# A change to a kernel

A Trainium2 kernel in Tile. Each change is traced through the code before it is run; then its result is given, and at the end why.

## The inputs

From the reference program:

~~~python
kernel_name = 'mk_cond_seq_d1_seqx_r2_8a3083'
~~~

The reference program's inputs, by name, type and shape:

~~~text
x: float32 [2, 2048, 512]
cond_1024: float32 [2, 512]
L0_cond_g1: float32 [512]
L0_cond_g2: float32 [512]
L0_cond_w_qkv: float32 [512, 1536]
L0_cond_b_qkv: float32 [1536]
L0_cond_w_ao: float32 [512, 512]
L0_cond_b_ao: float32 [512]
L0_cond_w_fc: float32 [512, 4096]
L0_cond_b_fc: float32 [4096]
L0_cond_w_fo: float32 [2048, 512]
L0_cond_b_fo: float32 [512]
L0_cond_w_t1: float32 [512, 1024]
L0_cond_b_t1: float32 [1024]
L0_cond_w_t2: float32 [512, 2048]
L0_cond_b_t2: float32 [2048]
~~~

## The kernel

This version passes the check below.

~~~python
import math
from contextlib import ExitStack
import numpy as np
import concourse.bass as bass
import concourse.tile as tile
from concourse import mybir
from concourse.masks import make_identity
from concourse._compat import with_exitstack
F32 = mybir.dt.float32
AF = mybir.ActivationFunctionType
ALU = mybir.AluOpType
AX = mybir.AxisListType
PSUM = bass.MemoryType.PSUM
P = 128
B, T, D, H = 2, 2048, 512, 16
HD = D // H
DFF = 4 * D
EPS = float(np.finfo(np.float32).eps)
KC = D // P
TB = 512
NB = T // TB
NT = TB // P
NKT = T // P
NG = D // P
NF = DFF // P
C_BQK = 0
C_G1 = C_BQK + 2 * KC
C_G2 = C_G1 + KC
C_BT1 = C_G2 + KC
C_BT2 = C_BT1 + 2 * KC
C_BFC = C_BT2 + 4 * KC
C_COND = C_BFC + 2 * NF
NCOL = C_COND + B * KC
@with_exitstack
def tile_cond_block(
    ctx: ExitStack,
    tc: tile.TileContext,
    x: bass.AP,
    cols: bass.AP,
    rows: bass.AP,
    w_qkv: bass.AP,
    w_ao: bass.AP,
    w_fc: bass.AP,
    w_fo: bass.AP,
    w_t1: bass.AP,
    w_t2: bass.AP,
    cos_t: bass.AP,
    sin_t: bass.AP,
    rot: bass.AP,
    out: bass.AP,
):
    nc = tc.nc
    mm = nc.tensor.matmul
    const = ctx.enter_context(tc.tile_pool(name="const", bufs=1))
    xpool = ctx.enter_context(tc.tile_pool(name="xpool", bufs=NB))
    stat = ctx.enter_context(tc.tile_pool(name="stat", bufs=2))
    cv = const.tile([P, NCOL], F32, name="cv")
    nc.sync.dma_start(out=cv, in_=cols)
    ident = const.tile([P, P], F32, name="ident")
    make_identity(nc, ident)
    ones = const.tile([P, P], F32, name="ones")
    nc.vector.memset(ones, 1.0)
    epsc = const.tile([P, 1], F32, name="epsc")
    nc.vector.memset(epsc, EPS)
    mpad = []
    for i in range(2):
        m = const.tile([P, P], F32, name=f"mpad{i}")
        nc.vector.memset(m, 0.0)
        mpad.append(m)
    def load_x(b):
        tiles = []
        for j in range(NB):
            xt = xpool.tile([P, NT, D], F32, tag="x", name=f"x_{b}_{j}")
            nc.sync.dma_start(
                out=xt,
                in_=x[b, j * TB : (j + 1) * TB, :].rearrange("(t p) d -> p t d", p=P),
            )
            tiles.append(xt)
        return tiles
    gain = const.tile([P, 2, B, KC], F32, name="gain")
    shift = const.tile([P, 2, B, KC], F32, name="shift")
    with tc.tile_pool(name="tw", bufs=1) as tw, tc.tile_pool(
        name="tps", bufs=1, space=PSUM
    ) as tps:
        wt1 = tw.tile([P, KC, 2 * D], F32, name="wt1")
        nc.sync.dma_start(out=wt1, in_=w_t1.rearrange("(k p) n -> p k n", p=P))
        wt2 = []
        for i in range(4):
            w = tw.tile([P, KC, D], F32, name=f"wt2_{i}")
            nc.sync.dma_start(
                out=w,
                in_=w_t2[:, i * D : (i + 1) * D].rearrange("(k p) n -> p k n", p=P),
            )
            wt2.append(w)
        x_b = load_x(0)
        cond = cv[:, C_COND : C_COND + B * KC].rearrange("p (k b) -> p k b", b=B)
        ps1 = tps.tile([P, 2 * KC, B], F32, name="ps1")
        for n in range(2 * KC):
            for k in range(KC):
                mm(
                    ps1[:, n, :],
                    wt1[:, k, n * P : (n + 1) * P],
                    cond[:, k, :],
                    start=(k == 0),
                    stop=(k == KC - 1),
                )
        t1 = tw.tile([P, 2 * KC, B], F32, name="t1")
        nc.vector.tensor_tensor(
            t1,
            ps1,
            cv[:, C_BT1 : C_BT1 + 2 * KC].unsqueeze(2).to_broadcast([P, 2 * KC, B]),
            ALU.add,
        )
        sg1 = tw.tile([P, KC, B], F32, name="sg1")
        nc.scalar.activation(sg1, t1[:, KC:, :], AF.Sigmoid)
        nc.vector.tensor_tensor(sg1, sg1, t1[:, KC:, :], ALU.mult)
        nc.vector.tensor_tensor(sg1, sg1, t1[:, :KC, :], ALU.mult)
        ps2 = tps.tile([P, 4 * KC, B], F32, name="ps2")
        for n in range(4 * KC):
            for k in range(KC):
                mm(
                    ps2[:, n, :],
                    wt2[n // KC][:, k, (n % KC) * P : (n % KC + 1) * P],
                    sg1[:, k, :],
                    start=(k == 0),
                    stop=(k == KC - 1),
                )
        t2 = tw.tile([P, 4 * KC, B], F32, name="t2")
        nc.vector.tensor_tensor(
            t2,
            ps2,
            cv[:, C_BT2 : C_BT2 + 4 * KC].unsqueeze(2).to_broadcast([P, 4 * KC, B]),
            ALU.add,
        )
        for n in range(2):
            g = cv[:, C_G1 + n * KC : C_G1 + (n + 1) * KC]
            for b in range(B):
                nc.vector.tensor_copy(
                    shift[:, n, b, :], t2[:, 2 * n * KC : (2 * n + 1) * KC, b]
                )
                nc.vector.scalar_tensor_tensor(
                    gain[:, n, b, :],
                    t2[:, (2 * n + 1) * KC : (2 * n + 2) * KC, b],
                    1.0,
                    g,
                    ALU.add,
                    ALU.mult,
                )
    wao = const.tile([P, KC, D], F32, name="wao")
    brow = const.tile([P, 3, D], F32, name="brow")
    rotm = const.tile([P, P], F32, name="rotm")
    def mean_square(dst, src, pool, name):
        junk = pool.tile([P, D], F32, tag="xn", name=name)
        nc.scalar.activation(junk, src, AF.Square, accum_out=dst)
    def rstd_of(dst, ss):
        nc.scalar.activation(dst, ss, AF.Sqrt, bias=epsc, scale=1.0 / D)
        nc.vector.reciprocal(dst, dst)
    def modulate(hT, xt, t, rstd, n, b, pool, pspool, name):
        xn = pool.tile([P, D], F32, tag="xn", name=f"xn_{name}")
        nc.vector.tensor_scalar(xn, xt[:, t, :], rstd, None, ALU.mult)
        pt = pspool.tile([P, KC, P], F32, tag="tr", name=f"pt_{name}")
        for c in range(KC):
            nc.tensor.transpose(pt[:, c, :], xn[:, c * P : (c + 1) * P], ident)
        for c in range(KC):
            dst = hT[c][:, t * P : (t + 1) * P]
            if c % 2 == 0:
                nc.vector.tensor_scalar(
                    dst,
                    pt[:, c, :],
                    gain[:, n, b, c : c + 1],
                    shift[:, n, b, c : c + 1],
                    ALU.mult,
                    ALU.add,
                )
            else:
                nc.vector.tensor_scalar(
                    dst,
                    pt[:, c, :],
                    gain[:, n, b, c : c + 1],
                    shift[:, n, b, c : c + 1],
                    ALU.mult,
                    ALU.add,
                )
    for b in range(B):
        if b > 0:
            x_b = load_x(b)
        ss2 = stat.tile([P, NB * NT], F32, tag="ss2", name=f"ss2_{b}")
        with tc.tile_pool(name=f"qkv{b}", bufs=1) as qkvp:
            qT = [
                qkvp.tile([P, NG, TB], F32, name=f"qT_{b}_{j}") for j in range(NB)
            ]
            kT = [
                qkvp.tile([P, NG, TB], F32, name=f"kT_{b}_{j}") for j in range(NB)
            ]
            v = [qkvp.tile([P, NT, D], F32, name=f"v_{b}_{j}") for j in range(NB)]
            with tc.tile_pool(name=f"a1_{b}", bufs=1) as wp, tc.tile_pool(
                name=f"a2_{b}", bufs=2
            ) as ap, tc.tile_pool(name=f"a3_{b}", bufs=3) as ap3, tc.tile_pool(
                name=f"ah_{b}", bufs=6
            ) as hp, tc.tile_pool(name=f"aps_{b}", bufs=2, space=PSUM) as aps:
                wqkv = []
                for i in range(3):
                    w = wp.tile([P, KC, D], F32, name=f"wqkv_{b}_{i}")
                    nc.sync.dma_start(
                        out=w,
                        in_=w_qkv[:, i * D : (i + 1) * D].rearrange(
                            "(k p) n -> p k n", p=P
                        ),
                    )
                    wqkv.append(w)
                    if b == 0 and i == 0:
                        nc.sync.dma_start(out=rotm, in_=rot)
                        nc.sync.dma_start(out=brow, in_=rows.partition_broadcast(P))
                hTs, tabs, rstds = {}, {}, {}
                def start_block(j):
                    ct = ap.tile([P, TB], F32, tag="cos", name=f"cos_{b}_{j}")
                    nc.sync.dma_start(out=ct, in_=cos_t[:, j * TB : (j + 1) * TB])
                    st = ap.tile([P, TB], F32, tag="sin", name=f"sin_{b}_{j}")
                    nc.sync.dma_start(out=st, in_=sin_t[:, j * TB : (j + 1) * TB])
                    tabs[j] = (ct, st)
                    ss = stat.tile([P, NT], F32, tag="ss", name=f"ss_{b}_{j}")
                    for t in range(NT):
                        mean_square(
                            ss[:, t : t + 1], x_b[j][:, t, :], ap3, f"sq_{b}_{j}_{t}"
                        )
                    rstds[j] = stat.tile([P, NT], F32, tag="rs", name=f"rs_{b}_{j}")
                    rstd_of(rstds[j], ss)
                    hTs[j] = [
                        hp.tile([P, TB], F32, tag="hT", name=f"hT_{b}_{j}_{c}")
                        for c in range(KC)
                    ]
                def norm_tile(j, t):
                    modulate(
                        hTs[j],
                        x_b[j],
                        t,
                        rstds[j][:, t : t + 1],
                        0,
                        b,
                        ap3,
                        aps,
                        f"a_{b}_{j}_{t}",
                    )
                    nc.gpsimd.tensor_tensor(
                        x_b[j][:, t, :], x_b[j][:, t, :], brow[:, 1, :], ALU.add
                    )
                def rotate(j, n, qs):
                    ct, st = tabs[j]
                    pr = aps.tile([P, TB], F32, tag="pr", name=f"pr_{b}_{j}_{n}")
                    mm(pr, rotm, qs, start=True, stop=True)
                    tt = ap.tile([P, TB], F32, tag="tt", name=f"tt_{b}_{j}_{n}")
                    nc.vector.tensor_tensor(tt, pr, st, ALU.mult)
                    nc.gpsimd.tensor_tensor(qs, qs, ct, ALU.mult)
                    dst = (qT if n < NG else kT)[j][:, n % NG, :]
                    nc.vector.tensor_tensor(dst, qs, tt, ALU.add)
                start_block(0)
                for t in range(NT):
                    norm_tile(0, t)
                for j in range(NB):
                    hT = hTs[j]
                    pend = None
                    for n in range(2 * NG):
                        pq = aps.tile([P, TB], F32, tag="pq", name=f"pq_{b}_{j}_{n}")
                        for k in range(KC):
                            mm(
                                pq,
                                wqkv[n // NG][:, k, (n % NG) * P : (n % NG + 1) * P],
                                hT[k],
                                start=(k == 0),
                                stop=(k == KC - 1),
                            )
                        qs = ap3.tile([P, TB], F32, tag="qs", name=f"qs_{b}_{j}_{n}")
                        nc.scalar.activation(
                            qs, pq, AF.Identity, bias=cv[:, C_BQK + n : C_BQK + n + 1]
                        )
                        if pend is not None:
                            rotate(j, *pend)
                        pend = (n, qs)
                    for t in range(NT):
                        pv = aps.tile([P, D], F32, tag="pv", name=f"pv_{b}_{j}_{t}")
                        for k in range(KC):
                            mm(
                                pv,
                                hT[k][:, t * P : (t + 1) * P],
                                wqkv[2][:, k, :],
                                start=(k == 0),
                                stop=(k == KC - 1),
                            )
                        nc.vector.tensor_tensor(v[j][:, t, :], pv, brow[:, 0, :], ALU.add)
                        if t == 0:
                            rotate(j, *pend)
                            if j + 1 < NB:
                                start_block(j + 1)
                    if j + 1 < NB:
                        for t in range(NT):
                            norm_tile(j + 1, t)
            with tc.tile_pool(name=f"b2_{b}", bufs=2) as bp, tc.tile_pool(
                name=f"b4_{b}", bufs=4
            ) as bp4, tc.tile_pool(
                name=f"bsc_{b}", bufs=2, space=PSUM
            ) as psc, tc.tile_pool(
                name=f"bacc_{b}", bufs=1, space=PSUM
            ) as pacc:
                if b == 0:
                    nc.sync.dma_start(
                        out=wao, in_=w_ao.rearrange("(k p) n -> p k n", p=P)
                    )
                scale = 1.0 / math.sqrt(HD)
                blocks = [(qb, g) for qb in range(NB) for g in range(NG)]
                negms, attnTs = {}, {}
                def max_steps(qb, g):
                    nm = f"{b}_{qb}_{g}"
                    negm = bp.tile([P, TB], F32, tag="negm", name=f"negm_{nm}")
                    pm = bp.tile([P, NT, 4, NB], F32, tag="pm", name=f"pm_{nm}")
                    negms[qb, g] = negm
                    steps = []
                    def partial(qt, kb, half):
                        tiles = []
                        for j in (2 * half, 2 * half + 1):
                            r = slice(32 * j, 32 * j + 32)
                            pp = psc.tile([P, TB], F32, tag="p1", name=f"p1_{nm}_{qt}_{kb}_{j}")
                            mm(
                                pp,
                                qT[qb][r, g, qt * P : (qt + 1) * P],
                                kT[kb][r, g, :],
                                start=True,
                                stop=True,
                            )
                            tiles.append((j, pp))
                        for j, pp in tiles:
                            nc.vector.tensor_reduce(
                                pm[:, qt, j, kb : kb + 1], pp, AX.X, ALU.max
                            )
                        if kb == NB - 1 and half == 1:
                            nc.vector.tensor_reduce(
                                mpad[qt % 2].rearrange("p (j r) -> p j r", r=32)[:, :, 0],
                                pm[:, qt],
                                AX.X,
                                ALU.max,
                                negate=True,
                            )
                    def turn(qt):
                        pp = psc.tile([P, TB], F32, tag="p1", name=f"pt_{nm}_{qt}")
                        nc.tensor.transpose(pp[:, :P], mpad[qt % 2], ident)
                        nc.vector.tensor_copy(negm[:, qt * P : (qt + 1) * P], pp[:, :P])
                    for qt in range(NT):
                        for kb in range(NB):
                            for half in range(2):
                                steps.append(lambda a=(qt, kb, half): partial(*a))
                                if qt > 0 and kb == 0 and half == 1:
                                    steps.append(lambda q=qt - 1: turn(q))
                    steps.append(lambda: turn(NT - 1))
                    return steps
                def project(qb, t):
                    py = psc.tile([P, D], F32, tag="p1", name=f"py_{b}_{qb}_{t}")
                    for c in range(KC):
                        mm(
                            py,
                            attnTs[qb][:, c, t * P : (t + 1) * P],
                            wao[:, c, :],
                            start=(c == 0),
                            stop=(c == KC - 1),
                        )
                    xt = x_b[qb][:, t, :]
                    nc.vector.tensor_tensor(xt, py, xt, ALU.add)
                    i = qb * NT + t
                    mean_square(ss2[:, i : i + 1], xt, bp, f"sq2_{b}_{i}")
                def weigh(qb, g, kt, pts, acc):
                    po, psum = acc
                    for j in range(4):
                        h0 = (4 * g + j) * HD
                        mm(
                            po[32 * j : 32 * j + 32, :],
                            v[kt // NT][:, kt % NT, h0 : h0 + HD],
                            pts[j // 2][:, j % 2, :],
                            start=(kt == 0),
                            stop=(kt == NKT - 1),
                        )
                    for j in range(4):
                        mm(
                            psum[32 * j : 32 * j + 32, :],
                            ones[:, :32],
                            pts[j // 2][:, j % 2, :],
                            start=(kt == 0),
                            stop=(kt == NKT - 1),
                        )
                def finish(qb, g, acc):
                    po, psum = acc
                    nm = f"{b}_{qb}_{g}"
                    if g == 0:
                        attnTs[qb] = bp.tile(
                            [P, NG, TB], F32, tag="attnT", name=f"attnT_{b}_{qb}"
                        )
                    os = bp.tile([P, TB], F32, tag="os", name=f"os_{nm}")
                    rs = bp.tile([P, TB], F32, tag="rsum", name=f"rsum_{nm}")
                    nc.scalar.copy(os, po)
                    nc.vector.tensor_copy(rs, psum)
                    nc.vector.reciprocal(rs, rs)
                    nc.gpsimd.tensor_tensor(attnTs[qb][:, g, :], os, rs, ALU.mult)
                for s in max_steps(*blocks[0]):
                    s()
                last = None
                for i, (qb, g) in enumerate(blocks):
                    steps = max_steps(*blocks[i + 1]) if i + 1 < len(blocks) else []
                    if g == 0 and qb > 0:
                        steps += [lambda a=(qb - 1, t): project(*a) for t in range(NT)]
                    steps.reverse()
                    def step():
                        if steps:
                            steps.pop()()
                    nm = f"{b}_{qb}_{g}"
                    for kt in range(NKT):
                        if last is not None:
                            weigh(*last)
                            if kt == 0:
                                finish(last[0], last[1], last[4])
                        step()
                        if kt == 0:
                            acc = (
                                pacc.tile([P, TB], F32, tag="po", name=f"po_{nm}"),
                                pacc.tile([P, TB], F32, tag="psum", name=f"psum_{nm}"),
                            )
                        scs = [
                            psc.tile([P, 2, TB], F32, tag="sc", name=f"sc_{nm}_{kt}_{a}")
                            for a in range(2)
                        ]
                        kk = slice((kt % NT) * P, (kt % NT + 1) * P)
                        for j in range(4):
                            r = slice(32 * j, 32 * j + 32)
                            mm(
                                scs[j // 2][:, j % 2, :],
                                kT[kt // NT][r, g, kk],
                                qT[qb][r, g, :],
                                start=True,
                                stop=False,
                            )
                        step()
                        for j in range(4):
                            r = slice(32 * j, 32 * j + 1)
                            mm(
                                scs[j // 2][:, j % 2, :],
                                ones[r, :],
                                negms[qb, g][r, :],
                                start=False,
                                stop=True,
                            )
                        pts = []
                        for a in range(2):
                            pt = bp4.tile(
                                [P, 2, TB], F32, tag="pt", name=f"pt_{nm}_{kt}_{a}"
                            )
                            nc.scalar.activation(pt, scs[a], AF.Exp, scale=scale)
                            pts.append(pt)
                        step()
                        last = (qb, g, kt, pts, acc)
                    while steps:
                        step()
                weigh(*last)
                finish(last[0], last[1], last[4])
                for t in range(NT):
                    project(NB - 1, t)
        with tc.tile_pool(name=f"c1_{b}", bufs=1) as wp, tc.tile_pool(
            name=f"c2_{b}", bufs=2
        ) as cp, tc.tile_pool(name=f"c3_{b}", bufs=3) as cp3, tc.tile_pool(
            name=f"ch_{b}", bufs=6
        ) as hp, tc.tile_pool(name=f"cu_{b}", bufs=NF + 1) as up, tc.tile_pool(
            name=f"cps_{b}", bufs=2, space=PSUM
        ) as cps:
            wfc, wfo = {}, []
            for i in range(4):
                for i2 in (i, 4 + i):
                    w = wp.tile([P, KC, D], F32, name=f"wfc_{b}_{i2}")
                    nc.sync.dma_start(
                        out=w,
                        in_=w_fc[:, i2 * D : (i2 + 1) * D].rearrange(
                            "(k p) n -> p k n", p=P
                        ),
                    )
                    wfc[i2] = w
            for i in range(4):
                w = wp.tile([P, KC, D], F32, name=f"wfo_{b}_{i}")
                nc.sync.dma_start(
                    out=w,
                    in_=w_fo[i * D : (i + 1) * D, :].rearrange("(k p) n -> p k n", p=P),
                )
                wfo.append(w)
            rstd2 = stat.tile([P, NB * NT], F32, tag="rs2", name=f"rs2_{b}")
            rstd_of(rstd2, ss2)
            hTs = {}
            def norm_tile2(j, t):
                if t == 0:
                    hTs[j] = [
                        hp.tile([P, TB], F32, tag="hT", name=f"gT_{b}_{j}_{c}")
                        for c in range(KC)
                    ]
                i = j * NT + t
                modulate(
                    hTs[j], x_b[j], t, rstd2[:, i : i + 1], 1, b, cp3, cps, f"c_{b}_{i}"
                )
                nc.gpsimd.tensor_tensor(
                    x_b[j][:, t, :], x_b[j][:, t, :], brow[:, 2, :], ALU.add
                )
            for t in range(NT):
                norm_tile2(0, t)
            for j in range(NB):
                hT = hTs[j]
                us = []
                for f in range(NF):
                    pa = cps.tile([P, TB], F32, tag="pa", name=f"pa_{b}_{j}_{f}")
                    pg = cps.tile([P, TB], F32, tag="pg", name=f"pg_{b}_{j}_{f}")
                    for pd, w in ((pg, wfc[4 + f // 4]), (pa, wfc[f // 4])):
                        for k in range(KC):
                            mm(
                                pd,
                                w[:, k, (f % 4) * P : (f % 4 + 1) * P],
                                hT[k],
                                start=(k == 0),
                                stop=(k == KC - 1),
                            )
                    ba = cv[:, C_BFC + f : C_BFC + f + 1]
                    bg = cv[:, C_BFC + NF + f : C_BFC + NF + f + 1]
                    sg = cp.tile([P, TB], F32, tag="sg", name=f"sg_{b}_{j}_{f}")
                    nc.scalar.activation(sg, pg, AF.Sigmoid, bias=bg)
                    nc.vector.scalar_tensor_tensor(sg, pg, bg, sg, ALU.add, ALU.mult)
                    u = up.tile([P, TB], F32, tag="u", name=f"u_{b}_{j}_{f}")
                    nc.vector.scalar_tensor_tensor(u, pa, ba, sg, ALU.add, ALU.mult)
                    us.append(u)
                for t in range(NT):
                    po = cps.tile([P, D], F32, tag="tr", name=f"pf_{b}_{j}_{t}")
                    for f in range(NF):
                        mm(
                            po,
                            us[f][:, t * P : (t + 1) * P],
                            wfo[f // 4][:, f % 4, :],
                            start=(f == 0),
                            stop=(f == NF - 1),
                        )
                    nc.vector.tensor_tensor(
                        x_b[j][:, t, :], po, x_b[j][:, t, :], ALU.add
                    )
                    if j + 1 < NB:
                        norm_tile2(j + 1, t)
                nc.sync.dma_start(
                    out=out[b, j * TB : (j + 1) * TB, :].rearrange(
                        "(t p) d -> p t d", p=P
                    ),
                    in_=x_b[j],
                )
def _rope_tables():
    f32 = np.float32
    inv = f32(1.0) / np.power(f32(10000.0), np.arange(0, HD, 2, dtype=f32) / f32(HD))
    ang = np.arange(T, dtype=f32)[:, None] * inv[None, :].astype(f32)
    chan = (np.arange(P) % HD) // 2
    rot = np.zeros((P, P), f32)
    i = np.arange(0, P, 2)
    rot[i + 1, i] = -1.0
    rot[i, i + 1] = 1.0
    cos, sin = (np.ascontiguousarray(f(ang).astype(f32).T[chan]) for f in (np.cos, np.sin))
    return cos, sin, rot
def kernel(**inputs):
    import concourse.bacc as _bacc
    from concourse.bass_utils import run_bass_kernel_spmd as _run
    w = {k.removeprefix("L0_cond_"): np.ascontiguousarray(v) for k, v in inputs.items()}
    def chunks(v):
        return v.reshape(-1, P).T
    cond = w["cond_1024"].T.reshape(KC, P, B).transpose(1, 0, 2).reshape(P, KC * B)
    cols = np.concatenate(
        [
            chunks(w["b_qkv"][: 2 * D]),
            chunks(w["g1"]),
            chunks(w["g2"]),
            chunks(w["b_t1"]),
            chunks(w["b_t2"]),
            chunks(w["b_fc"]),
            cond,
        ],
        axis=1,
    )
    rows = np.stack([w["b_qkv"][2 * D :], w["b_ao"], w["b_fo"]])
    cos, sin, rot = _rope_tables()
    given = {
        "x": w["x"],
        "cols": cols,
        "rows": rows,
        "w_qkv": w["w_qkv"],
        "w_ao": w["w_ao"],
        "w_fc": w["w_fc"],
        "w_fo": w["w_fo"],
        "w_t1": w["w_t1"],
        "w_t2": w["w_t2"],
        "cos": cos,
        "sin": sin,
        "rot": rot,
    }
    nc = _bacc.Bacc("TRN2", target_bir_lowering=False, num_devices=1)
    arrays, args = {}, []
    for name, a in given.items():
        a = np.ascontiguousarray(a)
        arrays[f"in_{name}_dram"] = a
        args.append(
            nc.dram_tensor(
                f"in_{name}_dram", a.shape, mybir.dt.from_np(a.dtype), kind="ExternalInput"
            ).ap()
        )
    args.append(nc.dram_tensor("out_0_dram", (B, T, D), F32, kind="ExternalOutput").ap())
    with tile.TileContext(nc) as tc:
        tile_cond_block(tc, *args)
    r = _run(nc, [arrays], core_ids=[0])
    return r.results[0]["out_0_dram"]
~~~

## The check

Each version is built for the chip and then run in the instruction-level simulator with its race detector on. The run must end, and the outputs must be finite and agree with the reference within bounds. A version can fail by a data race, a semaphore race, a deadlock, NaN or inf, wrong values, a read of memory that it has not written, or a refusal by the build. The simulator fills memory that was never written with NaN and refuses most reads of bytes that still belong to an earlier tile. Tile gives a tile its slot at its first write; tiles of one tag take their slots in the order in which the code first writes them, while other ready work may be reordered; a deadlock over slots is found when the kernel is built.

## Change 1, to the kernel above

~~~diff
--- before.py
+++ after.py
@@ -52,31 +52,14 @@
     nc = tc.nc
     mm = nc.tensor.matmul
     const = ctx.enter_context(tc.tile_pool(name="const", bufs=1))
-    xpool = ctx.enter_context(tc.tile_pool(name="xpool", bufs=NB))
+    xq = ctx.enter_context(tc.tile_pool(name="xq", bufs=NB))
     stat = ctx.enter_context(tc.tile_pool(name="stat", bufs=2))
     cv = const.tile([P, NCOL], F32, name="cv")
     nc.sync.dma_start(out=cv, in_=cols)
     ident = const.tile([P, P], F32, name="ident")
     make_identity(nc, ident)
-    ones = const.tile([P, P], F32, name="ones")
-    nc.vector.memset(ones, 1.0)
     epsc = const.tile([P, 1], F32, name="epsc")
     nc.vector.memset(epsc, EPS)
-    mpad = []
-    for i in range(2):
-        m = const.tile([P, P], F32, name=f"mpad{i}")
-        nc.vector.memset(m, 0.0)
-        mpad.append(m)
-    def load_x(b):
-        tiles = []
-        for j in range(NB):
-            xt = xpool.tile([P, NT, D], F32, tag="x", name=f"x_{b}_{j}")
-            nc.sync.dma_start(
-                out=xt,
-                in_=x[b, j * TB : (j + 1) * TB, :].rearrange("(t p) d -> p t d", p=P),
-            )
-            tiles.append(xt)
-        return tiles
     gain = const.tile([P, 2, B, KC], F32, name="gain")
     shift = const.tile([P, 2, B, KC], F32, name="shift")
     with tc.tile_pool(name="tw", bufs=1) as tw, tc.tile_pool(
@@ -92,7 +75,6 @@
                 in_=w_t2[:, i * D : (i + 1) * D].rearrange("(k p) n -> p k n", p=P),
             )
             wt2.append(w)
-        x_b = load_x(0)
         cond = cv[:, C_COND : C_COND + B * KC].rearrange("p (k b) -> p k b", b=B)
         ps1 = tps.tile([P, 2 * KC, B], F32, name="ps1")
         for n in range(2 * KC):
@@ -163,31 +145,20 @@
             nc.tensor.transpose(pt[:, c, :], xn[:, c * P : (c + 1) * P], ident)
         for c in range(KC):
             dst = hT[c][:, t * P : (t + 1) * P]
-            if c % 2 == 0:
-                nc.vector.tensor_scalar(
-                    dst,
-                    pt[:, c, :],
-                    gain[:, n, b, c : c + 1],
-                    shift[:, n, b, c : c + 1],
-                    ALU.mult,
-                    ALU.add,
-                )
-            else:
-                nc.vector.tensor_scalar(
-                    dst,
-                    pt[:, c, :],
-                    gain[:, n, b, c : c + 1],
-                    shift[:, n, b, c : c + 1],
-                    ALU.mult,
-                    ALU.add,
-                )
+            nc.vector.tensor_scalar(
+                dst,
+                pt[:, c, :],
+                gain[:, n, b, c : c + 1],
+                shift[:, n, b, c : c + 1],
+                ALU.mult,
+                ALU.add,
+            )
     for b in range(B):
-        if b > 0:
-            x_b = load_x(b)
+        x1 = []
         ss2 = stat.tile([P, NB * NT], F32, tag="ss2", name=f"ss2_{b}")
         with tc.tile_pool(name=f"qkv{b}", bufs=1) as qkvp:
             qT = [
-                qkvp.tile([P, NG, TB], F32, name=f"qT_{b}_{j}") for j in range(NB)
+                xq.tile([P, NG, TB], F32, tag="xq", name=f"qT_{b}_{j}") for j in range(NB)
             ]
             kT = [
                 qkvp.tile([P, NG, TB], F32, name=f"kT_{b}_{j}") for j in range(NB)
@@ -211,8 +182,16 @@
                     if b == 0 and i == 0:
                         nc.sync.dma_start(out=rotm, in_=rot)
                         nc.sync.dma_start(out=brow, in_=rows.partition_broadcast(P))
-                hTs, tabs, rstds = {}, {}, {}
+                x_b, hTs, tabs, rstds = {}, {}, {}, {}
                 def start_block(j):
+                    xt = ap.tile([P, NT, D], F32, tag="x", name=f"x_{b}_{j}")
+                    nc.sync.dma_start(
+                        out=xt,
+                        in_=x[b, j * TB : (j + 1) * TB, :].rearrange(
+                            "(t p) d -> p t d", p=P
+                        ),
+                    )
+                    x_b[j] = xt
                     ct = ap.tile([P, TB], F32, tag="cos", name=f"cos_{b}_{j}")
                     nc.sync.dma_start(out=ct, in_=cos_t[:, j * TB : (j + 1) * TB])
                     st = ap.tile([P, TB], F32, tag="sin", name=f"sin_{b}_{j}")
@@ -240,9 +219,6 @@
                         ap3,
                         aps,
                         f"a_{b}_{j}_{t}",
-                    )
-                    nc.gpsimd.tensor_tensor(
-                        x_b[j][:, t, :], x_b[j][:, t, :], brow[:, 1, :], ALU.add
                     )
                 def rotate(j, n, qs):
                     ct, st = tabs[j]
@@ -294,171 +270,165 @@
                     if j + 1 < NB:
                         for t in range(NT):
                             norm_tile(j + 1, t)
-            with tc.tile_pool(name=f"b2_{b}", bufs=2) as bp, tc.tile_pool(
+            with tc.tile_pool(name=f"bs_{b}", bufs=8) as bs, tc.tile_pool(
                 name=f"b4_{b}", bufs=4
-            ) as bp4, tc.tile_pool(
-                name=f"bsc_{b}", bufs=2, space=PSUM
-            ) as psc, tc.tile_pool(
-                name=f"bacc_{b}", bufs=1, space=PSUM
-            ) as pacc:
+            ) as bp4, tc.tile_pool(name=f"b2_{b}", bufs=2) as bp, tc.tile_pool(
+                name=f"bps4_{b}", bufs=4, space=PSUM
+            ) as ps4, tc.tile_pool(
+                name=f"bps2_{b}", bufs=2, space=PSUM
+            ) as ps2, tc.tile_pool(
+                name=f"bps1_{b}", bufs=1, space=PSUM
+            ) as ps1:
                 if b == 0:
                     nc.sync.dma_start(
                         out=wao, in_=w_ao.rearrange("(k p) n -> p k n", p=P)
                     )
                 scale = 1.0 / math.sqrt(HD)
-                blocks = [(qb, g) for qb in range(NB) for g in range(NG)]
-                negms, attnTs = {}, {}
-                def max_steps(qb, g):
-                    nm = f"{b}_{qb}_{g}"
-                    negm = bp.tile([P, TB], F32, tag="negm", name=f"negm_{nm}")
-                    pm = bp.tile([P, NT, 4, NB], F32, tag="pm", name=f"pm_{nm}")
-                    negms[qb, g] = negm
-                    steps = []
-                    def partial(qt, kb, half):
-                        tiles = []
-                        for j in (2 * half, 2 * half + 1):
+                class Unit:
+                    def __init__(self, qt, g):
+                        self.qt, self.g, self.nm = qt, g, f"{b}_{qt}_{g}"
+                        self.s = [
+                            bs.tile([P, T], F32, tag="s", name=f"s_{self.nm}_{j}")
+                            for j in range(4)
+                        ]
+                        self.pm = bp.tile([P, 4, NB], F32, tag="pm", name=f"pm_{self.nm}")
+                    def scores(self, kb):
+                        q, qs = qT[self.qt // NT], (self.qt % NT) * P
+                        pps = []
+                        for j in range(4):
                             r = slice(32 * j, 32 * j + 32)
-                            pp = psc.tile([P, TB], F32, tag="p1", name=f"p1_{nm}_{qt}_{kb}_{j}")
+                            pp = ps4.tile(
+                                [P, TB], F32, tag="sc", name=f"sc_{self.nm}_{kb}_{j}"
+                            )
                             mm(
                                 pp,
-                                qT[qb][r, g, qt * P : (qt + 1) * P],
-                                kT[kb][r, g, :],
+                                q[r, self.g, qs : qs + P],
+                                kT[kb][r, self.g, :],
                                 start=True,
                                 stop=True,
                             )
-                            tiles.append((j, pp))
-                        for j, pp in tiles:
-                            nc.vector.tensor_reduce(
-                                pm[:, qt, j, kb : kb + 1], pp, AX.X, ALU.max
-                            )
-                        if kb == NB - 1 and half == 1:
-                            nc.vector.tensor_reduce(
-                                mpad[qt % 2].rearrange("p (j r) -> p j r", r=32)[:, :, 0],
-                                pm[:, qt],
-                                AX.X,
+                            pps.append(pp)
+                        for j, pp in enumerate(pps):
+                            nc.vector.tensor_scalar(
+                                self.s[j][:, kb * TB : (kb + 1) * TB],
+                                pp,
+                                scale,
+                                None,
+                                ALU.mult,
                                 ALU.max,
-                                negate=True,
-                            )
-                    def turn(qt):
-                        pp = psc.tile([P, TB], F32, tag="p1", name=f"pt_{nm}_{qt}")
-                        nc.tensor.transpose(pp[:, :P], mpad[qt % 2], ident)
-                        nc.vector.tensor_copy(negm[:, qt * P : (qt + 1) * P], pp[:, :P])
-                    for qt in range(NT):
-                        for kb in range(NB):
-                            for half in range(2):
-                                steps.append(lambda a=(qt, kb, half): partial(*a))
-                                if qt > 0 and kb == 0 and half == 1:
-                                    steps.append(lambda q=qt - 1: turn(q))
-                    steps.append(lambda: turn(NT - 1))
-                    return steps
-                def project(qb, t):
-                    py = psc.tile([P, D], F32, tag="p1", name=f"py_{b}_{qb}_{t}")
+                                accum_out=self.pm[:, j, kb : kb + 1],
+                            )
+                    def softmax(self):
+                        nm = self.nm
+                        negm = bp.tile([P, 4], F32, tag="negm", name=f"negm_{nm}")
+                        nc.vector.tensor_reduce(negm, self.pm, AX.X, ALU.max, negate=True)
+                        rs = bp.tile([P, 4], F32, tag="rs", name=f"rs_{nm}")
+                        for j in range(4):
+                            nc.scalar.activation(
+                                self.s[j],
+                                self.s[j],
+                                AF.Exp,
+                                bias=negm[:, j : j + 1],
+                                accum_out=rs[:, j : j + 1],
+                            )
+                        nc.vector.reciprocal(rs, rs)
+                        self.rb = bp.tile([P, 4, HD], F32, tag="rb", name=f"rb_{nm}")
+                        nc.gpsimd.tensor_copy(
+                            self.rb, rs.unsqueeze(2).to_broadcast([P, 4, HD])
+                        )
+                    def turn(self, kt):
+                        tp = ps2.tile([P, 4, P], F32, tag="tp", name=f"tp_{self.nm}_{kt}")
+                        for j in range(4):
+                            nc.tensor.transpose(
+                                tp[:, j, :], self.s[j][:, kt * P : (kt + 1) * P], ident
+                            )
+                        pt = bp4.tile([P, 4, P], F32, tag="pt", name=f"pt_{self.nm}_{kt}")
+                        if kt < NKT // 2:
+                            nc.scalar.copy(pt, tp)
+                        else:
+                            nc.vector.tensor_copy(pt, tp)
+                        return pt
+                    def weigh(self, kt, pt):
+                        if kt == 0:
+                            self.po = ps1.tile([P, P], F32, tag="po", name=f"po_{self.nm}")
+                        for j in range(4):
+                            h0 = (4 * self.g + j) * HD
+                            mm(
+                                self.po[32 * j : 32 * j + 32, :],
+                                v[kt // NT][:, kt % NT, h0 : h0 + HD],
+                                pt[:, j, :],
+                                start=(kt == 0),
+                                stop=(kt == NKT - 1),
+                            )
+                    def spread(self):
+                        pr = ps1.tile([P, P], F32, tag="pm", name=f"pr_{self.nm}")
+                        mm(
+                            pr,
+                            self.rb.rearrange("p j d -> p (j d)"),
+                            ident,
+                            start=True,
+                            stop=True,
+                        )
+                        self.rt = bp.tile([P, P], F32, tag="rt", name=f"rt_{self.nm}")
+                        nc.scalar.copy(self.rt, pr)
+                    def finish(self):
+                        nc.vector.tensor_tensor(
+                            attnTs[self.qt][:, self.g, :], self.po, self.rt, ALU.mult
+                        )
+                def project(qt):
+                    j, t = divmod(qt, NT)
+                    py = ps1.tile([P, D], F32, tag="pm", name=f"py_{b}_{qt}")
                     for c in range(KC):
                         mm(
                             py,
-                            attnTs[qb][:, c, t * P : (t + 1) * P],
+                            attnTs[qt][:, c, :],
                             wao[:, c, :],
                             start=(c == 0),
                             stop=(c == KC - 1),
                         )
-                    xt = x_b[qb][:, t, :]
-                    nc.vector.tensor_tensor(xt, py, xt, ALU.add)
-                    i = qb * NT + t
-                    mean_square(ss2[:, i : i + 1], xt, bp, f"sq2_{b}_{i}")
-                def weigh(qb, g, kt, pts, acc):
-                    po, psum = acc
-                    for j in range(4):
-                        h0 = (4 * g + j) * HD
-                        mm(
-                            po[32 * j : 32 * j + 32, :],
-                            v[kt // NT][:, kt % NT, h0 : h0 + HD],
-                            pts[j // 2][:, j % 2, :],
-                            start=(kt == 0),
-                            stop=(kt == NKT - 1),
-                        )
-                    for j in range(4):
-                        mm(
-                            psum[32 * j : 32 * j + 32, :],
-                            ones[:, :32],
-                            pts[j // 2][:, j % 2, :],
-                            start=(kt == 0),
-                            stop=(kt == NKT - 1),
-                        )
-                def finish(qb, g, acc):
-                    po, psum = acc
-                    nm = f"{b}_{qb}_{g}"
+                    if t == 0:
+                        x1.append(xq.tile([P, NT, D], F32, tag="xq", name=f"x1_{b}_{j}"))
+                    xt = x1[j][:, t, :]
+                    nc.vector.tensor_tensor(xt, py, xrs[qt], ALU.add)
+                    junk = bp.tile([P, D], F32, tag="sq", name=f"sq2_{b}_{qt}")
+                    nc.scalar.activation(
+                        junk, xt, AF.Square, accum_out=ss2[:, qt : qt + 1]
+                    )
+                attnTs, xrs = {}, {}
+                units = [(qt, g) for qt in range(NKT) for g in range(NG)]
+                cur = Unit(*units[0])
+                for kb in range(NB):
+                    cur.scores(kb)
+                cur.softmax()
+                prev = None
+                for i, (qt, g) in enumerate(units):
                     if g == 0:
-                        attnTs[qb] = bp.tile(
-                            [P, NG, TB], F32, tag="attnT", name=f"attnT_{b}_{qb}"
-                        )
-                    os = bp.tile([P, TB], F32, tag="os", name=f"os_{nm}")
-                    rs = bp.tile([P, TB], F32, tag="rsum", name=f"rsum_{nm}")
-                    nc.scalar.copy(os, po)
-                    nc.vector.tensor_copy(rs, psum)
-                    nc.vector.reciprocal(rs, rs)
-                    nc.gpsimd.tensor_tensor(attnTs[qb][:, g, :], os, rs, ALU.mult)
-                for s in max_steps(*blocks[0]):
-                    s()
-                last = None
-                for i, (qb, g) in enumerate(blocks):
-                    steps = max_steps(*blocks[i + 1]) if i + 1 < len(blocks) else []
-                    if g == 0 and qb > 0:
-                        steps += [lambda a=(qb - 1, t): project(*a) for t in range(NT)]
-                    steps.reverse()
-                    def step():
-                        if steps:
-                            steps.pop()()
-                    nm = f"{b}_{qb}_{g}"
+                        attnTs[qt] = bp.tile(
+                            [P, NG, P], F32, tag="attnT", name=f"attnT_{b}_{qt}"
+                        )
+                        xr = bp.tile([P, D], F32, tag="xr", name=f"xr_{b}_{qt}")
+                        nc.sync.dma_start(out=xr, in_=x[b, qt * P : (qt + 1) * P, :])
+                        nc.gpsimd.tensor_tensor(xr, xr, brow[:, 1, :], ALU.add)
+                        xrs[qt] = xr
+                    nxt = Unit(*units[i + 1]) if i + 1 < len(units) else None
+                    pend = None
                     for kt in range(NKT):
-                        if last is not None:
-                            weigh(*last)
-                            if kt == 0:
-                                finish(last[0], last[1], last[4])
-                        step()
-                        if kt == 0:
-                            acc = (
-                                pacc.tile([P, TB], F32, tag="po", name=f"po_{nm}"),
-                                pacc.tile([P, TB], F32, tag="psum", name=f"psum_{nm}"),
-                            )
-                        scs = [
-                            psc.tile([P, 2, TB], F32, tag="sc", name=f"sc_{nm}_{kt}_{a}")
-                            for a in range(2)
-                        ]
-                        kk = slice((kt % NT) * P, (kt % NT + 1) * P)
-                        for j in range(4):
-                            r = slice(32 * j, 32 * j + 32)
-                            mm(
-                                scs[j // 2][:, j % 2, :],
-                                kT[kt // NT][r, g, kk],
-                                qT[qb][r, g, :],
-                                start=True,
-                                stop=False,
-                            )
-                        step()
-                        for j in range(4):
-                            r = slice(32 * j, 32 * j + 1)
-                            mm(
-                                scs[j // 2][:, j % 2, :],
-                                ones[r, :],
-                                negms[qb, g][r, :],
-                                start=False,
-                                stop=True,
-                            )
-                        pts = []
-                        for a in range(2):
-                            pt = bp4.tile(
-                                [P, 2, TB], F32, tag="pt", name=f"pt_{nm}_{kt}_{a}"
-                            )
-                            nc.scalar.activation(pt, scs[a], AF.Exp, scale=scale)
-                            pts.append(pt)
-                        step()
-                        last = (qb, g, kt, pts, acc)
-                    while steps:
-                        step()
-                weigh(*last)
-                finish(last[0], last[1], last[4])
-                for t in range(NT):
-                    project(NB - 1, t)
+                        pt = cur.turn(kt)
+                        if nxt is not None and kt % 2 == 0 and kt < 2 * NB:
+                            nxt.scores(kt // 2)
+                        if pend is not None:
+                            cur.weigh(*pend)
+                        pend = (kt, pt)
+                        if kt == 1:
+                            cur.spread()
+                        if kt == 4 and g == 0 and qt > 0:
+                            project(qt - 1)
+                        if nxt is not None and kt == 2 * NB - 1:
+                            nxt.softmax()
+                    cur.weigh(*pend)
+                    cur.finish()
+                    cur = nxt
+                project(NKT - 1)
         with tc.tile_pool(name=f"c1_{b}", bufs=1) as wp, tc.tile_pool(
             name=f"c2_{b}", bufs=2
         ) as cp, tc.tile_pool(name=f"c3_{b}", bufs=3) as cp3, tc.tile_pool(
@@ -495,10 +465,10 @@
                     ]
                 i = j * NT + t
                 modulate(
-                    hTs[j], x_b[j], t, rstd2[:, i : i + 1], 1, b, cp3, cps, f"c_{b}_{i}"
+                    hTs[j], x1[j], t, rstd2[:, i : i + 1], 1, b, cp3, cps, f"c_{b}_{i}"
                 )
                 nc.gpsimd.tensor_tensor(
-                    x_b[j][:, t, :], x_b[j][:, t, :], brow[:, 2, :], ALU.add
+                    x1[j][:, t, :], x1[j][:, t, :], brow[:, 2, :], ALU.add
                 )
             for t in range(NT):
                 norm_tile2(0, t)
@@ -536,7 +506,7 @@
                             stop=(f == NF - 1),
                         )
                     nc.vector.tensor_tensor(
-                        x_b[j][:, t, :], po, x_b[j][:, t, :], ALU.add
+                        x1[j][:, t, :], po, x1[j][:, t, :], ALU.add
                     )
                     if j + 1 < NB:
                         norm_tile2(j + 1, t)
@@ -544,7 +514,7 @@
                     out=out[b, j * TB : (j + 1) * TB, :].rearrange(
                         "(t p) d -> p t d", p=P
                     ),
-                    in_=x_b[j],
+                    in_=x1[j],
                 )
 def _rope_tables():
     f32 = np.float32
~~~

### Trace

1. The diff in order, without judgement.
   - `xpool` becomes `xq` with `bufs=NB`; `ones`, `mpad` and `load_x` go.
   - The early `x_b = load_x(0)` goes.
   - `modulate` merges two equal branches.
   - Each batch starts `x1 = []`; `qT` moves from `qkvp` to `xq`, tag "xq".
   - `start_block` loads x into pool `ap`, tag "x", two slots; the `brow[:, 1, :]` add leaves `norm_tile`.
   - Attention is rewritten: `s` 8 slots, `pt` 4, small tiles 2; PSUM "sc" 4, "tp" 2, "po" 1, "pm" 1.
   - `project` creates `x1` tiles in `xq`, tag "xq", and the MLP and the store read `x1`.

2. Removed names. `ones`, `mpad` and `load_x` were used only in the old attention and for loading; no line of the new attention names them. The `modulate` branches were identical. Both close at once.

3. The new x load. `xt` in `ap` is written whole by `nc.sync.dma_start` before `mean_square` reads it, and `norm_tile(j, t)` reads `x_b[j]` last. With two slots, x_2 takes the slot of x_0, whose last read is `norm_tile(0, 3)`, long before `start_block(2)` in the code. No later line holds x_0, so that slot comes free.

4. PSUM. "sc" is `[P, TB]` F32, 2 KiB, four slots; "tp" is `[P, 4, P]`, 2 KiB, two slots; "po" and "pm" take a bank each. 4 + 2 + 1 + 1 = 8 banks, exactly the number the Trainium skill's PSUM page gives. The four `weigh` matmuls for j = 0..3 write partitions 0, 32, 64 and 96 onward of `po`, separate quadrants, so one `start` does not clear another's bits.

5. SBUF in the attention phase, bytes per partition, each tile rounded up on the safe side to 128 bytes. Constants: cv 384, ident 512, epsc, gain and shift 384 together, wao 8192, brow 6144, rotm 512, giving 16128. `stat` is 4 × 128 × 2 = 1024. `xq` is 4 × 8192 = 32768. kT and v take 65536, `s` takes 8 × 8192 = 65536, and pt takes 8192. `bp` is (3 × 128 + 512 + 512 + 3 × 2048) × 2 = 15104. The total is 204288. The usable space is about 208 KiB, so it fits with about 8,500 spare.

6. Operands. `nc.gpsimd.tensor_copy` reads `rs` and writes `rb`, both in SBUF. `finish` reads one PSUM tensor, `self.po`, and one SBUF tensor, `self.rt`. `spread` multiplies `rb` flattened to `[P, P]` by `ident`, which yields the transpose, so row 32j+d of `pr` holds head j's reciprocal by query. That matches the rows of `po`. The accumulation in `scores` uses `ALU.max` as second op with scalar2 None; the Trainium skill does not say how that reduces, and the intended per-block maximum is what the code expects.

7. Slots of tag "xq". Is a slot free when x1 is first written? `NB = T // TB = 2048 // 512 = 4`, so there are four slots. In phase A, `rotate(j, n, qs)` writes qT_0_0, qT_0_1, qT_0_2 and qT_0_3 in turn; these occupy all four. The fifth tile of the tag is x1_0_0, first written in `project(0)` by `nc.vector.tensor_tensor(xt, py, xrs[qt], ALU.add)`. It must wait until qT_0_0 is released.

8. When is qT_0_0 released? `scores` reads `qT[self.qt // NT]`, with NT = 4, so qt = 0..3 all read qT[0]. Its last reader is unit (3, 3), whose `nxt.scores` calls stand inside the loop of unit (3, 2). `project(0)` stands under `kt == 4 and g == 0 and qt > 0`, first met in unit (1, 0). At that point unit (1, 1) still has its last block's read of qT[0] ahead, and units (1, 2) through (3, 3) have all of theirs.

9. Can the scheduler run those reads ahead of the blocked write? Other ready work may be reordered, so the chain needs following.
   - The blocked write reads `py_0_0`, which holds the only "pm" slot.
   - The next "pm" tile is `pr` of unit (1, 1), from `cur.spread()`; unit (1, 0) did its spread at kt 1, before the project. So `pr` of (1, 1) waits for `py_0_0`.
   - `finish` of (1, 1) reads `self.rt`, copied from that `pr`, so it waits too.
   - `finish` is the last reader of `po` of (1, 1). "po" has one slot, so `weigh` at kt 0 of (1, 2) waits.
   - Without `weigh`, the `pt` tiles of (1, 2) stay held; four slots fill after kt 0..3 and `turn` stops at kt 4.
   - Thus the four `s` tiles of (1, 2) stay held. `s` has eight slots, two units; (1, 3) takes the other half, and (2, 0) cannot get its tiles.
   - Units (2, 0) to (3, 3) therefore never write scores, and qT_0_0 keeps its readers.

10. The ring closes: x1_0_0 write → release of qT_0_0 → scores of (3, 3) → `s` slots → `turn` → `pt` → `weigh` → `po` → `finish` of (1, 1) → `spread` → "pm" → `py_0_0` → x1_0_0 write. No reordering opens it, because each arrow is a data dependency or a fixed slot order within a tag.

11. Remaining places. "xr" and "attnT" have two slots and only qt − 1 and qt are live, so those close. In the MLP every row of `x1[j]` is written by `project` before `norm_tile2` reads it, so the rename is complete. For batch 1 the qT tiles would wait on the store of x1, which precedes them; that is never reached.

12. Forecast: nothing in space or operands is seen to be refused first. The four-slot tag shared by four live qT tiles and the first x1 tile locks on every schedule, already in batch 0, and the build should report the cycle over slots.

Verdict before the run: it deadlocks (chance of passing: 3 in 100).

### Result

The version deadlocked.

~~~text
DeadlockException: Deadlock detected!
Tile xr_0_2_3090 (needed by I-3091, InstDMACopy from kernel.py::410) is waiting for a slot of tag 'xr' of pool 'b2_0' (bufs=2); all of that tag's slots are held by xr_0_0_1113, xr_0_1_2097.
Tile x1_0_0_2202 (needed by I-2203, InstTensorTensor from kernel.py::392) is waiting for a slot of tag 'xq' of pool 'xq' (bufs=4); all of that tag's slots are held by qT_0_0_214, qT_0_1_215, qT_0_2_216, qT_0_3_217.
Tile pr_0_1_1_2390 (needed by I-2391, InstMatmult from kernel.py::365) is waiting for a slot of tag 'pm' of pool 'bps1_0' (bufs=1); all of that tag's slots are held by py_0_0_2197.
Tile po_0_1_2_2630 (needed by I-2631, InstMatmult from kernel.py::356) is waiting for a slot of tag 'po' of pool 'bps1_0' (bufs=1); all of that tag's slots are held by po_0_1_1_2385.
Tile pt_0_1_2_4_2678 (needed by I-2679, InstTensorCopy from kernel.py::347) is waiting for a slot of tag 'pt' of pool 'b4_0' (bufs=4); all of that tag's slots are held by pt_0_1_2_0_2609, pt_0_1_2_1_2628, pt_0_1_2_2_2644, pt_0_1_2_3_2667.
Tile tp_0_1_2_6_2707 (needed by I-2708, InstMatmult from kernel.py::342) is waiting for a slot of tag 'tp' of pool 'bps2_0' (bufs=2); all of that tag's slots are held by tp_0_1_2_4_2673, tp_0_1_2_5_2696.
Tile s_0_2_0_0_2844 (needed by I-2864, InstTensorScalarPtr from kernel.py::312) is waiting for a slot of tag 's' of pool 'bs_0' (bufs=8); all of that tag's slots are held by s_0_1_2_0_2354, s_0_1_2_1_2355, s_0_1_2_2_2356, s_0_1_2_3_2357, s_0_1_3_0_2599, s_0_1_3_1_2600, s_0_1_3_2_2601, s_0_1_3_3_2602.
Tile sc_0_2_0_1_0_2891 (needed by I-2892, InstMatmult from kernel.py::303) is waiting for a slot of tag 'sc' of pool 'bps4_0' (bufs=4); all of that tag's slots are held by sc_0_2_0_0_0_2856, sc_0_2_0_0_1_2858, sc_0_2_0_0_2_2860, sc_0_2_0_0_3_2862.
Tile rb_0_1_3_2749 (needed by I-2750, InstTensorCopy from kernel.py::336) is waiting for a slot of tag 'rb' of pool 'b2_0' (bufs=2); all of that tag's slots are held by rb_0_1_1_2259, rb_0_1_2_2504.
[cut]
~~~

## Trying a fix

Steps 7 to 10 found this fault. The printed part of the cut message names it: x1_0_0_2202 waits on tag 'xq', bufs=4, behind qT_0_0_214 to qT_0_3_217; py_0_0_2197 holds 'pm'. Each project must therefore come NT query tiles later, with 'attnT' four deep.

~~~diff
--- before.py
+++ after.py
@@ -390,10 +390,13 @@
                         x1.append(xq.tile([P, NT, D], F32, tag="xq", name=f"x1_{b}_{j}"))
                     xt = x1[j][:, t, :]
-                    nc.vector.tensor_tensor(xt, py, xrs[qt], ALU.add)
+                    xr = bp.tile([P, D], F32, tag="xr", name=f"xr_{b}_{qt}")
+                    nc.sync.dma_start(out=xr, in_=x[b, qt * P : (qt + 1) * P, :])
+                    nc.gpsimd.tensor_tensor(xr, xr, brow[:, 1, :], ALU.add)
+                    nc.vector.tensor_tensor(xt, py, xr, ALU.add)
                     junk = bp.tile([P, D], F32, tag="sq", name=f"sq2_{b}_{qt}")
                     nc.scalar.activation(
                         junk, xt, AF.Square, accum_out=ss2[:, qt : qt + 1]
                     )
-                attnTs, xrs = {}, {}
+                attnTs = {}
                 units = [(qt, g) for qt in range(NKT) for g in range(NG)]
                 cur = Unit(*units[0])
@@ -404,11 +407,7 @@
                 for i, (qt, g) in enumerate(units):
                     if g == 0:
-                        attnTs[qt] = bp.tile(
+                        attnTs[qt] = bp4.tile(
                             [P, NG, P], F32, tag="attnT", name=f"attnT_{b}_{qt}"
                         )
-                        xr = bp.tile([P, D], F32, tag="xr", name=f"xr_{b}_{qt}")
-                        nc.sync.dma_start(out=xr, in_=x[b, qt * P : (qt + 1) * P, :])
-                        nc.gpsimd.tensor_tensor(xr, xr, brow[:, 1, :], ALU.add)
-                        xrs[qt] = xr
                     nxt = Unit(*units[i + 1]) if i + 1 < len(units) else None
                     pend = None
@@ -422,6 +421,6 @@
                         if kt == 1:
                             cur.spread()
-                        if kt == 4 and g == 0 and qt > 0:
-                            project(qt - 1)
+                        if kt == 4 and g == 0 and qt >= NT:
+                            project(qt - NT)
                         if nxt is not None and kt == 2 * NB - 1:
                             nxt.softmax()
@@ -429,5 +428,6 @@
                     cur.finish()
                     cur = nxt
-                project(NKT - 1)
+                for qt in range(NKT - NT, NKT):
+                    project(qt)
         with tc.tile_pool(name=f"c1_{b}", bufs=1) as wp, tc.tile_pool(
             name=f"c2_{b}", bufs=2
~~~

x1_0_0 is now first written in unit (4, 0), after the last scores on qT_0_0; later blocks keep that distance. project(qt - NT) precedes the finish that needs its attnT slot, so four suffice. Two more 2048-byte slots raise attention to 208384 of about 212,800 bytes, and the MLP is unchanged. Loading xr inside project keeps two slots enough. The main risk left is a hidden fault, above all the maximum accumulation in scores. Chance of passing: 84 in 100.

The patched version passed the check.

The run confirms that the ring is gone and that the attention phase, 208384 bytes by this count, fits; the patched version was not run on a chip. The patch removes the fault itself. In code order the residual rows now load inside `project`, no longer at `g == 0`, and four projects stand after the last unit. The cause's "must therefore come NT query tiles later" is too strong. `project(0)` could already stand in unit (3, 3), because the last scores on qT_0_0 are issued in unit (3, 2). A fifth 'xq' slot would also open the ring.

## Why change 1 failed

The rule: a first write waits while all slots of its tag are held, and no reordering helps when the holders' remaining reads depend on that write, through data or through other slots. It comes from slot allocation in Tile and is checked while the kernel is built.

In the original kernel `qT` had its own slots in `qkvp`, and `x_b` was loaded whole beforehand, so `project` needed no new slot for its result.

On a chip. The build stops while the instructions are being ordered, so no program exists and nothing reaches a chip.

The trace in hindsight. Steps 7, 8 and 10 decided it and hold. One false step: 9, "Units (2, 0) to (3, 3) therefore never write scores". sc_0_2_0_0_0 to sc_0_2_0_0_3 are held, so the first block of unit (2, 0) had its PSUM slots; what waits is the write into s_0_2_0_0, and the next block at sc_0_2_0_1_0. In the same step "`turn` stops at kt 4" holds for the copy into 'pt' only, since 'tp' tiles of kt 4 and 5 were placed. The ring stands regardless.

The attention total of 204288 bytes in step 5 recounts correctly for the failing version with its rounding to 128 bytes. The doubt in step 6 about the `ALU.max` accumulation is settled for the simulator only: the patched version keeps that code and passes. The waits on 'xr' and 'rb' follow from the same ring.

To carry over. When tiles of two lifetimes are put under one tag, find the last read of the oldest tile and check that the first write of the newcomer comes after it in code order, or that a spare slot exists. If neither holds, follow which slots of any tag the blocked write keeps held: the build locks when the last reads of every tile that holds a slot of its tag depend on that write through data or through those slots.
